# A change to a kernel

A Trainium2 kernel in Tile for eight cores. Each change is traced through the code before it is run; then its result is given, and at the end why.

## The inputs

From the reference program:

~~~python
kernel_name = 'mk_prb_d1_jaxref_r4_27c7b6'
~~~

The reference program's inputs, by name, type and shape, before any split over the cores:

~~~text
L0_attn_x: bfloat16 [4, 1024, 256]
L0_attn_W: bfloat16 [512, 256]
L0_ffn_Wq: bfloat16 [256, 256]
L0_ffn_Wk_c: bfloat16 [256, 64]
L0_ffn_Wv_c: bfloat16 [256, 64]
L0_ffn_Wk: bfloat16 [64, 256]
L0_ffn_Wv: bfloat16 [64, 256]
L0_ffn_Wo: bfloat16 [256, 256]
L0_ffn_W_shared_in: bfloat16 [256, 1024]
L0_ffn_W_shared_out: bfloat16 [512, 256]
L0_ffn_W1_shared: bfloat16 [256, 1024]
L0_ffn_W2_experts: bfloat16 [8, 512, 256]
L0_ffn_Wg_gate: bfloat16 [256, 2]
L0_ffn_We_gate: bfloat16 [256, 8]
L0_ffn_group_bias: bfloat16 [2]
L0_ffn_expert_bias: bfloat16 [8]
L0_ffn_norm1_w: bfloat16 [256]
L0_ffn_norm2_w: bfloat16 [256]
~~~

## The kernel

This version passes the check below. Parts that the changes do not touch are left out, as marked.

~~~python
import numpy as np
import concourse.bass as bass
import concourse.tile as tile
from concourse import mybir
BF = mybir.dt.bfloat16
HF = mybir.dt.float16
F32 = mybir.dt.float32
ALU = mybir.AluOpType
ACTF = mybir.ActivationFunctionType
AX = mybir.AxisListType
SHIFT2 = 30.0
LMIN, LMAX = 1e-30, 1e30
def input_shard_spec():
    return {"L0_attn_x": (("core_a", "core_b"), None, None)}
def _tables():
    inv = 1.0 / 10000.0 ** (np.arange(0, 16, 2, dtype=np.float64) / 16)
    pos = np.arange(1024, dtype=np.float64)
    ang = pos[:, None] * inv[None, :]
    sin, cos = np.sin(ang), np.cos(ang)
    c16 = np.repeat(cos, 2, axis=1).T
    sgn = np.where(np.arange(16) % 2 == 0, -1.0, 1.0)[:, None]
    s16 = np.repeat(sin, 2, axis=1).T * sgn
    tk, tq = [], []
    for h in range(2):
        own = np.concatenate([np.arange(128) + 128 * (2 * i + h) for i in range(4)])
        oth = np.concatenate([np.arange(128) + 128 * (2 * i + 1 - h) for i in range(4)])
        order = np.concatenate([own, oth])
        t = np.concatenate([c16[:, order], s16[:, order]], 0)
        tk.append(np.tile(t, (4, 1)))
        cs = np.stack([c16[:, own], s16[:, own]], 0) * 0.25
        tq.append(cs.reshape(2, 16, 4, 128).transpose(3, 2, 0, 1))
    tk = np.stack(tk).astype(np.float16)
    tq = np.stack(tq).astype(np.float16)
    k = np.arange(128)
    tri = (k[:, None] <= k[None, :]).astype(np.float16)
    msk = np.stack([np.stack([tri, np.full((128, 128), float(h))], 1) for h in range(2)]).astype(np.float16)
    return tk, tq, msk
def kernel(tc, ins, outs):
    nc = tc.nc
    out = outs[0]
    I = {k.replace("L0_", ""): v for k, v in ins.items()}
    tk_np, tq_np, msk_np = _tables()
    d_tk = nc.inline_tensor(tk_np, name="tabk")
    d_tq = nc.inline_tensor(tq_np, name="tabq")
    d_msk = nc.inline_tensor(msk_np, name="maskd")
    d_idh = nc.inline_tensor(np.eye(128, dtype=np.float16), name="ident16")
    d_idf = nc.inline_tensor(np.eye(128, dtype=np.float32), name="ident32")
    tl = (np.arange(4)[None, :] < np.arange(4)[:, None]).astype(np.float32)
    d_tl = nc.inline_tensor(np.broadcast_to(tl.reshape(1, 1, 16), (128, 2, 16)).copy(), name="trilow")
    from contextlib import ExitStack
    with ExitStack() as es:
        cst = es.enter_context(tc.sbuf_pool(name="cst", bufs=1))
        work = es.enter_context(tc.sbuf_pool(name="work", bufs=4))
        pp = es.enter_context(tc.sbuf_pool(name="pp", bufs=12))
        ps = es.enter_context(tc.psum_pool(name="ps", bufs=1))
        uid = [0]
        def at(off, shape, dt, nm):
            uid[0] += 1
            return ps.tile(shape, dt, offset=off, name=f"{nm}_{uid[0]}")
        def bank(b, shape, dt, nm):
            return at(2048 * b, shape, dt, nm)
        scr = cst.tile([128, 2], F32, name="scr")
        nc.vector.memset(scr[:], 1.0)
        nc.scalar.activation(scr[:, 0:1], scr[:, 0:1], ACTF.Sqrt)
        pid = nc.sync.partition_id()
        h = nc.sync.snap(pid % 2, min_val=0, max_val=1)
        ho = nc.sync.snap(1 - h, min_val=0, max_val=1)
        x = I["attn_x"][0].rearrange("(i t p) d -> t p i d", t=2, p=128)
        x_all = cst.tile([128, 8, 256], BF, name="x_all")
        nc.sync.dma_start(out=x_all[:, 0:4, :], in_=x[bass.ds(h, 1)].squeeze(0))
        nc.sync.dma_start(out=x_all[:, 4:8, :], in_=x[bass.ds(ho, 1)].squeeze(0))
        kp = lambda a: a.rearrange("(k p) c -> p k c", p=128)
        idh = cst.tile([128, 128], HF, name="idh")
        nc.scalar.dma_start(out=idh[:], in_=d_idh[:, :])
        wkvc = cst.tile([128, 2, 128], BF, name="wkvc")
        nc.scalar.dma_start(out=wkvc[:, :, 0:64], in_=kp(I["ffn_Wk_c"][:, :]))
        nc.scalar.dma_start(out=wkvc[:, :, 64:128], in_=kp(I["ffn_Wv_c"][:, :]))
        wk_n = cst.tile([64, 256], BF, name="wk_n")
        nc.scalar.dma_start(out=wk_n[:], in_=I["ffn_Wk"][:, :])
        wq = cst.tile([128, 2, 256], BF, name="wq")
        nc.scalar.dma_start(out=wq[:], in_=kp(I["ffn_Wq"][:, :]))
        tk = cst.tile([128, 1024], HF, name="tk")
        nc.sync.dma_start(out=tk[:], in_=d_tk[bass.ds(h, 1), :, :].squeeze(0))
        tq = cst.tile([128, 4, 2, 16], HF, name="tq")
        nc.sync.dma_start(out=tq[:], in_=d_tq[bass.ds(h, 1), :, :, :, :].squeeze(0))
        wv = cst.tile([128, 256], BF, name="wv")
        nc.vector.memset(wv[0:64, :], 0.0)
        nc.sync.dma_start(out=wv[64:128, :], in_=I["ffn_Wv"][:, :])
        msk = cst.tile([128, 2, 128], HF, name="msk")
        nc.sync.dma_start(out=msk[:], in_=d_msk[bass.ds(h, 1), :, :, :].squeeze(0))
        w_at = cst.tile([128, 4, 256], BF, name="w_at")
        nc.sync.dma_start(out=w_at[:], in_=kp(I["attn_W"][:, :]))
        wo = cst.tile([128, 4, 256], BF, name="wo")
        nc.gpsimd.memset(wo[:], 0.0)
        wo_d = I["ffn_Wo"][:, :].rearrange("(c j e) d -> j e c d", j=4, e=16)
        for j in range(4):
            nc.sync.dma_start(out=wo[32 * j:32 * j + 16, :, :], in_=wo_d[j])
        n1 = cst.tile([128, 256], BF, name="n1")
        nc.sync.dma_start(out=n1[:], in_=I["ffn_norm1_w"][:].partition_broadcast(128))
        n2 = cst.tile([128, 256], BF, name="n2")
        nc.sync.dma_start(out=n2[:], in_=I["ffn_norm2_w"][:].partition_broadcast(128))
        gw = cst.tile([128, 2, 10], BF, name="gw")
        nc.sync.dma_start(out=gw[:, :, 0:2], in_=kp(I["ffn_Wg_gate"][:, :]))
        nc.sync.dma_start(out=gw[:, :, 2:10], in_=kp(I["ffn_We_gate"][:, :]))
        gb = cst.tile([128, 10], BF, name="gb")
        nc.sync.dma_start(out=gb[:, 0:2], in_=I["ffn_group_bias"][:].partition_broadcast(128))
        nc.sync.dma_start(out=gb[:, 2:10], in_=I["ffn_expert_bias"][:].partition_broadcast(128))
        trl = cst.tile([128, 2, 16], F32, name="trl")
        nc.sync.dma_start(out=trl[:], in_=d_tl[:, :, :])
        win = cst.tile([128, 2, 2, 1024], BF, name="win")
        nc.sync.dma_start(out=win[:, :, 0, :], in_=kp(I["ffn_W_shared_in"][:, :]))
        nc.sync.dma_start(out=win[:, :, 1, :], in_=kp(I["ffn_W1_shared"][:, :]))
        wso = cst.tile([128, 4, 256], BF, name="wso")
        nc.sync.dma_start(out=wso[:], in_=kp(I["ffn_W_shared_out"][:, :]))
        w2 = cst.tile([128, 4, 8, 256], BF, name="w2")
        for e in range(8):
            nc.sync.dma_start(out=w2[:, :, e, :], in_=kp(I["ffn_W2_experts"][e]))
        V = cst.tile([128, 8, 16, 32], HF, name="V")
        nc.gpsimd.memset(V[:, :, :, 16:32].rearrange("p s h e -> p (s h) e"), 1.0)
        mh = cst.tile([128, 4], F32, name="mh")
        nc.gpsimd.memset(mh[:], -0.5)
        onesb = cst.tile([128, 1], BF, name="onesb")
        nc.vector.memset(onesb[:], 1.0)
        idb = cst.tile([128, 128], BF, name="idb")
        wkab = cst.tile([128, 16, 2, 16], BF, name="wkab")
        nc.vector.memset(wkab[64:128], 0.0)
        wkab_f = wkab[:].rearrange("p h t e -> p (h t e)")
        def prep():
            wk_v = wk_n[:].rearrange("p (h e) -> p h e", e=16)
            wk_s = wk_n[:].rearrange("p (h e t) -> p h e t", e=8, t=2)
            nc.gpsimd.tensor_copy(wkab[0:64, :, 0, :], wk_v)
            kd = wkab[0:64, :, 1, :].rearrange("p h (e t) -> p h e t", t=2)
            nc.gpsimd.tensor_copy(kd[:, :, :, 0], wk_s[:, :, :, 1])
            nc.gpsimd.tensor_copy(kd[:, :, :, 1], wk_s[:, :, :, 0])
            nc.gpsimd.tensor_copy(idb[:], idh[:])
            nc.gpsimd.tensor_scalar(n1s[:], n1[:], 16.0, None, op0=ALU.mult)
            nc.gpsimd.tensor_scalar(n2s[:], n2[:], 16.0, None, op0=ALU.mult)
        def rsqrt(o, i, eps, n):
            t = work.tile([128, n], F32, name=f"rt{n}")
            nc.gpsimd.tensor_scalar(t[:], i, eps, None, op0=ALU.add)
            nc.gpsimd.tensor_tensor(o, t[:], mh[:, 0:n], op=ALU.pow)
        xn = cst.tile([128, 8, 256], HF, name="xn")
        xnT = cst.tile([128, 2, 1024], HF, name="xnT")
        mv = cst.tile([128, 8, 2], F32, name="mv")
        sd = cst.tile([128, 8], F32, name="sd")
        rs = cst.tile([128, 8], F32, name="rs")
        nb = cst.tile([128, 8], F32, name="nb")
        kvcT = cst.tile([128, 1024], HF, name="kvcT")
        kT = [cst.tile([128, 1024], HF, name=f"kT{c}") for c in range(4)]
        qT = [cst.tile([128, 4, 128], HF, name=f"qT{t}") for t in range(4)]
        li1 = cst.tile([128, 4], F32, name="li1")
        linv = cst.tile([128, 17, 4], F32, name="linv")
        n1s = cst.tile([128, 256], F32, name="n1s")
        n2s = cst.tile([128, 256], F32, name="n2s")
        base = cst.tile([128, 4, 256], F32, name="base")
        w1T = cst.tile([128, 2, 256], BF, name="w1T")
        GT = cst.tile([128, 2, 512], HF, name="GT")
        oT1 = cst.tile([128, 2, 512], BF, name="oT1")
        P1 = [cst.tile([128, 2, (4 - j) * 128], BF, name=f"P1_{j}") for j in range(4)]
        res = cst.tile([128, 4, 256], BF, name="res")
        ons = [cst.tile([128, 4, 32], HF, name=f"on{i}") for i in range(4)]
        for o in ons:
            nc.gpsimd.memset(o[:], 0.0)
        every = [cst.tile([128, 8, 256], BF, name=f"every{i}") for i in range(4)]
        okall = cst.tile([128, 8, 1], F32, name="okall")
        ones32 = cst.tile([128, 1], F32, name="ones32")
        nc.vector.memset(ones32[:], 1.0)
        flag = cst.tile([1, 1], mybir.dt.int32, name="flag")
        ces = ExitStack()
        cc = ces.enter_context(tc.collective(replica_groups=[list(range(8))], shared_outs=[e[:] for e in every] + [okall[:]], sems=5))
        ov_out = out.rearrange("b (i h p) d -> i p b h d", h=2, p=128)
        PE, ACT, DVE, POOL = "pe", "act", "dve", "pool"
        nodes = {}
        H = {}
        def N(name, eng, dur, deps, fn, prio=50, bank=None, free=None):
            nodes[name] = dict(name=name, eng=eng, dur=dur, deps=list(deps), fn=fn, prio=prio, bank=bank, free=free, order=len(nodes))
        cw = lambda cols: 0.5 * cols + 20
        def f_nb():
            nc.vector.scalar_tensor_tensor(nb[:], mv[:, :, 0], -1.0, rs[:], op0=ALU.mult, op1=ALU.mult)
        def f_xn(s):
            if s == 7:
                nc.scalar.activation(xn[:, s, :], x_all[:, s, :], ACTF.Identity, bias=nb[:, s:s + 1], scale=rs[:, s:s + 1])
            else:
                nc.vector.tensor_scalar(xn[:, s, :], x_all[:, s, :], mv[:, s, 0:1], rs[:, s:s + 1], op0=ALU.subtract, op1=ALU.mult)
        def f_tr(g, k, off):
            tp = H["tr", g, k] = at(off, [128, 4, 128], HF, "tp")
            for j in range(4):
                nc.tensor.transpose(tp[:, j, :], xn[:, 4 * g + j, k * 128:(k + 1) * 128], idh[:])
        def f_trc(g, k):
            dst = xnT[:, k, 512 * g:512 * g + 512]
            src = H["tr", g, k][:].rearrange("p a b -> p (a b)")
            if k == 0:
                nc.vector.tensor_copy(dst, src)
            else:
                nc.scalar.copy(dst, src)
        def f_kvc(g, off):
            p = H["kvc", g] = at(off, [128, 512], F32, "kvp")
            for k in range(2):
                nc.tensor.matmul(p[:], lhsT=wkvc[:, k, :], rhs=xnT[:, k, 512 * g:512 * g + 512], start=(k == 0), stop=(k == 1))
        def f_kvcc(g):
            nc.scalar.copy(kvcT[:, 512 * g:512 * g + 512], H["kvc", g][:])
        def f_kp(c, g, off):
            p = H["kp", c, g] = at(off, [128, 512], F32, "kp")
            nc.tensor.matmul(p[:], lhsT=wkab_f[:, c * 128:(c + 1) * 128], rhs=kvcT[:, 512 * g:512 * g + 512], start=True, stop=True)
        def f_km(c, g):
            nc.vector.tensor_mul(kT[c][:, 512 * g:512 * g + 512], H["kp", c, g][:], tk[:, 512 * g:512 * g + 512])
        def f_qp(t, off):
            p = H["qp", t] = at(off, [128, 256], F32, "qp")
            for k in range(2):
                nc.tensor.matmul(p[:], lhsT=xnT[:, k, t * 128:(t + 1) * 128], rhs=wq[:, k, :], start=(k == 0), stop=(k == 1))
        def f_qm(t, i):
            p = H["qp", t]
            bc = tq[:, t, i, :].unsqueeze(1).to_broadcast([128, 16, 16])
            if i == 0:
                qc = H["qc", t] = work.tile([128, 16, 16], HF, name="qc")
                nc.vector.tensor_mul(qc[:], p[:].rearrange("p (h e) -> p h e", e=16), bc)
            else:
                qs = H["qs", t] = work.tile([128, 16, 16], HF, name="qs")
                v4 = lambda a: a.rearrange("p h (e t) -> p h e t", t=2)
                nc.vector.tensor_mul(v4(qs[:]), p[:].rearrange("p (h e t) -> p h e t", e=8, t=2)[:, :, :, ::-1], v4(bc))
        def f_qa(t):
            qr = H["qr", t] = work.tile([128, 16, 2, 16], HF, name="qr")
            b2 = lambda a: a[:].unsqueeze(2).to_broadcast([128, 16, 2, 16])
            nc.vector.tensor_add(qr[:], b2(H["qc", t]), b2(H["qs", t]))
        def f_qx(t, off):
            p = H["qx", t] = at(off, [128, 4, 128], HF, "qx")
            for c in range(4):
                nc.tensor.transpose(p[:, c, :], H["qr", t][:, 4 * c:4 * c + 4, :, :].rearrange("p h d e -> p (h d e)"), idh[:])
        def f_qe(t):
            nc.vector.tensor_copy(qT[t][:], H["qx", t][:])
        def f_vp(s2, off):
            p = H["vp", s2] = at(off, [128, 2, 256], F32, "vp")
            for j in range(2):
                s = 2 * s2 + j
                nc.tensor.matmul(p[:, j, :], lhsT=kvcT[:, s * 128:(s + 1) * 128], rhs=wv[:], start=True, stop=True)
        def f_vc(s2):
            o = V[:, 2 * s2:2 * s2 + 2, :, 0:16].rearrange("p s h e -> p (s h) e")
            i = H["vp", s2][:].rearrange("p s (h e) -> p (s h) e", e=16)
            if s2 < 2:
                nc.scalar.copy(o, i)
            else:
                nc.vector.tensor_copy(o, i)
        def f_g(m, off):
            p = H["g", m] = at(off, [128, 512], F32, "gp")
            for k in range(2):
                nc.tensor.matmul(p[:], lhsT=w_at[:, k, m * 128:(m + 1) * 128], rhs=xnT[:, k, 0:512], start=(k == 0), stop=(k == 1))
        def f_gc(m):
            nc.vector.tensor_copy(GT[:, m, :], H["g", m][:])
        def f_w(off):
            tp = H["w"] = at(off, [128, 2, 2, 128], BF, "wtp")
            for m in range(2):
                for e in range(2):
                    nc.tensor.transpose(tp[:, m, e, :], w_at[:, 2 + e, m * 128:(m + 1) * 128], idb[:])
        def f_wc():
            nc.vector.tensor_copy(w1T[:], H["w"][:].rearrange("p m a b -> p m (a b)"))
        def f_s1(j, off):
            W = (4 - j) * 128
            sc = H["s1", j] = at(off[0], [128, 2, 512], F32, "sc1")
            for o in range(2):
                s = j + 4 * o
                for k in range(2):
                    nc.tensor.matmul(sc[:, o, 0:W], lhsT=xnT[:, k, s * 128:(s + 1) * 128], rhs=GT[:, k, j * 128:512], start=(k == 0), stop=(k == 1))
        def f_e1(j):
            nc.scalar.activation(P1[j][:], H["s1", j][:, :, 0:(4 - j) * 128], ACTF.Exp)
        def f_mk(j):
            nc.gpsimd.tensor_mul(P1[j][:, :, 0:128], P1[j][:, :, 0:128], msk[:])
        def f_o(m, q, off):
            p = H["o", m, q] = at(off, [128, 256], F32, "op")
            jm = 2 * q + 2
            for j in range(jm):
                lo = max(j, 2 * q)
                for o in range(2):
                    nc.tensor.matmul(p[:, (lo - 2 * q) * 128:256], lhsT=xn[:, j + 4 * o, m * 128:(m + 1) * 128],
                                     rhs=P1[j][:, o, (lo - j) * 128:(2 * q + 2 - j) * 128],
                                     start=(j == 0 and o == 0), stop=(j == jm - 1 and o == 1))
        def f_oc(m, q):
            nc.vector.tensor_copy(oT1[:, m, 256 * q:256 * q + 256], H["o", m, q][:])
        def f_l(off):
            p = H["l"] = at(off, [128, 4], F32, "lp")
            for i in range(4):
                for j in range(i + 1):
                    for o in range(2):
                        nc.tensor.matmul(p[:, i:i + 1], lhsT=P1[j][:, o, (i - j) * 128:(i - j + 1) * 128], rhs=onesb[:],
                                         start=(j == 0 and o == 0), stop=(j == i and o == 1))
        def f_lc():
            nc.vector.reciprocal(linv[:, 16, :], H["l"][:])
        def f_f(i, off):
            p = H["f", i] = at(off, [128, 256], F32, "fp")
            for m in range(2):
                nc.tensor.matmul(p[:], lhsT=oT1[:, m, i * 128:(i + 1) * 128], rhs=w1T[:, m, :], start=(m == 0), stop=(m == 1))
        def f_fc(i):
            nc.vector.scalar_tensor_tensor(base[:, i, :], H["f", i][:], linv[:, 16, i:i + 1], xn[:, i, :], op0=ALU.mult, op1=ALU.add)
        def f_fx(i):
            nc.gpsimd.tensor_add(base[:, i, :], base[:, i, :], x_all[:, i, :])
# ... lines 295 to 307 left out
        def f_e(n, jp):
            P = H["P", n, jp] = pp.tile([128, 2, 512], BF, name="P")
            nc.scalar.activation(P[:], H["s", n, jp][:], ACTF.Exp, bias=-SHIFT2)
        def f_pv(g, part, off):
            b, c = divmod(g, 4)
            if part == 0:
                H["pv", g] = at(off, [128, 128], F32, "pv")
            pv = H["pv", g]
            for s in range(4 * part, 4 * part + 4):
                n, u = 2 * g + s // 4, s % 4
                for j in range(4):
                    nc.tensor.matmul(pv[32 * j:32 * j + 32, :], lhsT=V[:, s, 4 * c + j, :],
                                     rhs=H["P", n, j // 2][:, j % 2, u * 128:(u + 1) * 128], start=(s == 0), stop=(s == 7),
                                     tile_position=(0, 32 * j))
        def f_t1(g):
            t = H["t1", g] = work.tile([128, 4, 32], F32, name="ot")
            nc.vector.transpose(t[:].rearrange("p a e -> p (a e)"), H["pv", g][:])
        def f_t2(g, k):
            b, c = divmod(g, 4)
            t, on = H["t1", g], ons[g % 4]
            if k == 0:
                nc.vector.reciprocal(linv[:, g, :], t[:, :, 16])
            elif k == 1:
                nc.vector.tensor_mul(on[:, :, 0:16], t[:, :, 0:16], linv[:, g, :].unsqueeze(2).to_broadcast([128, 4, 16]))
            else:
                if c == 0:
                    H["onT", b] = work.tile([128, 4, 128], HF, name="onT")
                nc.vector.transpose(H["onT", b][:, c, :], on[:].rearrange("p a e -> p (a e)"))
        def f_sa(t, off):
            p = H["sa", t] = at(off, [128, 256], F32, "sa")
            for c in range(4):
                nc.tensor.matmul(p[:], lhsT=H["onT", t][:, c, :], rhs=wo[:, c, :], start=(c == 0), stop=(c == 3))
        def f_y(t):
            y = H["y", t] = work.tile([128, 256], F32, name="y")
            nc.vector.tensor_add(y[:], H["sa", t][:], xn[:, t, :])
        def f_ss(t, src):
            ss = H["ss", src, t] = work.tile([128, 1], F32, name=f"ss{src}")
            sq = work.tile([128, 256], F32, name="sq")
            a = H[src, t]
            nc.vector.scalar_tensor_tensor(sq[:], a[:], 1.0, a[:], op0=ALU.mult, op1=ALU.mult, accum_out=ss[:])
        def f_rm(t, src):
            rr = H["rr", src, t] = work.tile([128, 1], F32, name=f"rr{src}")
            rsqrt(rr[:], H["ss", src, t][:], 256e-6, 1)
        def f_x1(t):
            x1 = H["x1", t] = work.tile([128, 256], HF, name="x1")
            nc.vector.scalar_tensor_tensor(x1[:], H["y", t][:], H["rr", "y", t][:], n1s[:], op0=ALU.mult, op1=ALU.mult)
        def f_xt(t, off):
            tp = H["xt", t] = at(off, [128, 2, 128], HF, "tp3")
            for k in range(2):
                nc.tensor.transpose(tp[:, k, :], H["x1", t][:, k * 128:(k + 1) * 128], idh[:])
        def f_xc(t):
            x1T = H["x1T", t] = work.tile([128, 2, 128], HF, name="x1T")
            nc.vector.tensor_copy(x1T[:], H["xt", t][:])
        def f_ga(t, off):
            p = H["ga", t] = at(off, [128, 10], F32, "gp2")
            for k in range(2):
                nc.tensor.matmul(p[:], lhsT=H["x1T", t][:, k, :], rhs=gw[:, k, :], start=(k == 0), stop=(k == 1))
        g3 = lambda a: a.rearrange("p (g e) -> p g e", g=2)
        def f_gA(t, k):
            if k == 0:
                H["lg", t] = work.tile([128, 10], F32, name="lg")
                nc.vector.tensor_add(H["lg", t][:], H["ga", t][:], gb[:])
            elif k == 1:
                H["mg", t] = work.tile([128, 2], F32, name="mg")
                nc.vector.tensor_reduce(H["mg", t][:], g3(H["lg", t][:, 2:10]), axis=AX.X, op=ALU.max)
            else:
                ev = H["ev", t] = work.tile([128, 10], F32, name="ev")
                nc.vector.tensor_sub(g3(ev[:, 0:8]), g3(H["lg", t][:, 2:10]), H["mg", t][:].unsqueeze(2).to_broadcast([128, 2, 4]))
        def f_gP(t):
            lg = H["lg", t]
            gd = H["gd", t] = work.tile([128, 2], F32, name="gd")
            nc.gpsimd.tensor_sub(gd[:, 0:1], lg[:, 0:1], lg[:, 1:2])
            nc.gpsimd.tensor_sub(gd[:, 1:2], lg[:, 1:2], lg[:, 0:1])
            gs = H["gs", t] = work.tile([128, 2], F32, name="gs")
            nc.gpsimd.tensor_scalar(gs[:, 0:1], gd[:, 0:1], 0.0, None, op0=ALU.is_ge)
            nc.gpsimd.tensor_scalar(gs[:, 1:2], gd[:, 1:2], 0.0, None, op0=ALU.is_gt)
        def f_gB(t):
            gd = H["gd", t]
            nc.vector.tensor_scalar(H["ev", t][:, 8:10], gd[:], gd[:, 0:1], gd[:, 1:2], op0=ALU.min, op1=ALU.min)
        def f_gX(t):
            ex = H["gex", t] = work.tile([128, 10], F32, name="ex")
            nc.scalar.activation(ex[:], H["ev", t][:], ACTF.Exp)
        def f_gC(t, k):
# ... lines 391 to 393 left out
            if k == 0:
                H["c1", t] = work.tile([128, 2, 4, 4], F32, name="c1")
                nc.vector.tensor_tensor(H["c1", t][:], b, a, op=ALU.is_gt)
            elif k == 1:
                H["c2", t] = work.tile([128, 2, 16], F32, name="c2")
# ... lines 399 to 404 left out
            else:
                rk = H["rk", t] = work.tile([128, 8], F32, name="rk")
                nc.vector.tensor_reduce(g3(rk[:]), H["c1", t][:], axis=AX.X, op=ALU.add)
        def f_gD(t, k):
            ex = H["gex", t]
            if k == 0:
                H["es", t] = work.tile([128, 2], F32, name="es_")
                nc.vector.tensor_reduce(H["es", t][:], g3(ex[:, 0:8]), axis=AX.X, op=ALU.add)
            elif k == 1:
                H["dn", t] = work.tile([128, 2], F32, name="dn")
                nc.vector.scalar_tensor_tensor(H["dn", t][:], ex[:, 8:10], 1.0, H["es", t][:], op0=ALU.add, op1=ALU.mult)
            elif k == 2:
                H["dr", t] = work.tile([128, 2], F32, name="dr")
                nc.vector.reciprocal(H["dr", t][:], H["dn", t][:])
            elif k == 3:
                H["gq", t] = work.tile([128, 2], F32, name="gq")
                nc.vector.scalar_tensor_tensor(H["gq", t][:], H["gs", t][:], 0.5, H["dr", t][:], op0=ALU.mult, op1=ALU.mult)
            elif k == 4:
                we = H["wp", t] = work.tile([128, 8], F32, name="wp")
                nc.vector.scalar_tensor_tensor(we[:], H["rk", t][:], 1.5, ex[:, 0:8], op0=ALU.is_lt, op1=ALU.mult)
            else:
                we = H["we", t] = work.tile([128, 8], F32, name="we")
                nc.vector.tensor_mul(g3(we[:]), g3(H["wp", t][:]), H["gq", t][:].unsqueeze(2).to_broadcast([128, 2, 4]))
        def f_in(t, m, ab, part, off):
            if part == 0:
                H["in", t, m, ab] = at(off, [128, 4, 128], F32, "hp")
            p = H["in", t, m, ab]
            for i in (2 * part, 2 * part + 1):
                for k in range(2):
                    nc.tensor.matmul(p[:, i, :], lhsT=win[:, k, m, ab * 512 + i * 128: ab * 512 + (i + 1) * 128], rhs=H["x1T", t][:, k, :],
                                     start=(k == 0), stop=(k == 1))
        def f_ta(t, m):
            th = H["th", t, m] = work.tile([128, 4, 128], F32, name="th")
            nc.scalar.activation(th[:], H["in", t, m, 0][:], ACTF.Tanh, scale=0.5)
        def f_ha(t, m):
            sl = H["sl", t, m] = work.tile([128, 4, 128], HF, name="sl")
            nc.vector.scalar_tensor_tensor(sl[:], H["th", t, m][:], 1.0, H["in", t, m, 0][:], op0=ALU.add, op1=ALU.mult)
        def f_hb(t, m):
            hT = H["hT", t, m] = work.tile([128, 4, 128], HF, name=f"hT{m}")
            nc.vector.tensor_mul(hT[:], H["sl", t, m][:], H["in", t, m, 1][:])
        def f_so(t, part, off):
            if part == 0:
                H["so", t] = at(off, [128, 256], F32, "so")
            for i in (2 * part, 2 * part + 1):
                nc.tensor.matmul(H["so", t][:], lhsT=H["hT", t, 0][:, i, :], rhs=wso[:, i, :], start=(i == 0), stop=(i == 3))
        def f_soc(t):
            acc = H["acc", t] = work.tile([128, 256], F32, name="acc")
            nc.vector.scalar_tensor_tensor(acc[:], H["so", t][:], 0.5, H["x1", t][:], op0=ALU.mult, op1=ALU.add)
        def f_ex(t, e0, part, off):
            if part == 0:
                H["ex", t, e0] = at(off, [128, 256], F32, "ep")
            for i in (2 * part, 2 * part + 1):
                nc.tensor.matmul(H["ex", t, e0][:], lhsT=H["hT", t, 1][:, i, :], rhs=w2[:, i, e0, :], start=(i == 0), stop=(i == 3))
        def f_exc(t, e0):
            acc = H["acc", t]
            nc.vector.scalar_tensor_tensor(acc[:], H["ex", t, e0][:], H["we", t][:, e0:e0 + 1], acc[:], op0=ALU.mult, op1=ALU.add)
        def f_exa(t, e0):
            tm = H["exa", t, e0] = work.tile([128, 256], F32, name="exa")
            nc.scalar.activation(tm[:], H["ex", t, e0][:], ACTF.Identity, scale=H["we", t][:, e0:e0 + 1])
        def f_exs(t, i):
            a = H["exa", t, 1] if i == 0 else H["accb", t]
            if i == 0:
                H["accb", t] = work.tile([128, 256], F32, name="accb")
            nc.gpsimd.tensor_add(H["accb", t][:], a[:], H["exa", t, 2 * i + 3][:])
        def f_acs(t):
            nc.vector.tensor_add(H["acc", t][:], H["acc", t][:], H["accb", t][:])
        def f_an(t):
            H["an", t] = work.tile([128, 256], F32, name="an")
            nc.vector.tensor_mul(H["an", t][:], H["acc", t][:], n2s[:])
        def f_sq(t):
            H["sq2", t] = work.tile([128, 1], F32, name="sq2")
            nc.scalar.activation(H["sq2", t][:], H["ss", "acc", t][:], ACTF.Sqrt, bias=256e-6)
        def f_rq(t):
            H["rr", "acc", t] = work.tile([128, 1], F32, name="rracc")
            nc.vector.reciprocal(H["rr", "acc", t][:], H["sq2", t][:])
        def f_fr(t):
            nc.vector.scalar_tensor_tensor(res[:, t, :], H["an", t][:], H["rr", "acc", t][:], base[:, t, :], op0=ALU.mult, op1=ALU.add)
        def f_tl():
            nc.scalar.activation(scr[:, 0:1], scr[:, 0:1], ACTF.Sqrt)
        def f_r1(t):
            acc = H["acc", t]
            if t < 3:
                nc.gpsimd.tensor_scalar(acc[:], acc[:], H["rr", "acc", t][:], None, op0=ALU.mult)
                nc.gpsimd.tensor_mul(acc[:], acc[:], n2s[:])
                nc.gpsimd.tensor_add(res[:, t, :], acc[:], base[:, t, :])
                return
            nc.vector.scalar_tensor_tensor(acc[:], acc[:], H["rr", "acc", t][:], n2s[:], op0=ALU.mult, op1=ALU.mult)
            nc.vector.tensor_add(res[:, t, :], acc[:], base[:, t, :])
        def f_bc(t):
            inc = cc.remote_dma_broadcast_einops(every[t][:], res[:, t, :], remote_sem=cc.sems[t], repeat="R p f -> S p R f")
            cc.wait_inc(cc.sems[t], inc, acquire=[every[t][:]])
            for b in range(4):
                nc.sync.dma_start(out=ov_out[t, :, b], in_=every[t][:, 2 * b:2 * b + 2, :])
        def f_ck(k):
            lv = linv[:].rearrange("p a b -> p (a b)")
            if k == 0:
                H["ok"] = work.tile([128, 68], F32, name="ok")
                nc.vector.tensor_scalar(H["ok"][:], lv, LMIN, None, op0=ALU.is_ge)
            elif k == 1:
                H["ok2"] = work.tile([128, 68], F32, name="ok2")
                nc.vector.scalar_tensor_tensor(H["ok2"][:], lv, LMAX, H["ok"][:], op0=ALU.is_le, op1=ALU.mult)
            else:
                H["okp"] = work.tile([128, 1], F32, name="okp")
                nc.vector.tensor_reduce(H["okp"][:], H["ok2"][:], axis=AX.X, op=ALU.min)
        def f_cb():
            inc = cc.remote_dma_broadcast_einops(okall[:], H["okp"][:], remote_sem=cc.sems[4], repeat="R p f -> S p R f")
            cc.wait_inc(cc.sems[4], inc, acquire=[okall[:]])
        def f_cr():
            H["okm"] = work.tile([128, 1], F32, name="okm")
            nc.vector.tensor_reduce(H["okm"][:], okall[:].rearrange("p r f -> p (r f)"), axis=AX.X, op=ALU.min)
        def f_cm(off):
            H["okc"] = at(off, [1, 1], F32, "okc")
            nc.tensor.matmul(H["okc"][:], lhsT=H["okm"][:], rhs=ones32[:], start=True, stop=True)
        def f_cf():
            nc.vector.tensor_copy(flag[:], H["okc"][:])
# ... lines 520 to 555 left out
        for j in range(4):
            W = (4 - j) * 128
# ... lines 558 to 598 left out
            def two(name, fn, deps, prio, dur=256 + 20):
                N(name, PE, dur, deps, F(fn, 0), prio=prio, bank="misc")
                N(name + ("b",), PE, dur, [name], F(fn, 1), prio=min(prio, 4), bank=name)
# ... lines 602 to 645 left out
        def schedule(T0, verbose=False):
            HOP = 200.0
            def hop(a, b):
                if a == b:
                    return {PE: 0.0, ACT: 60.0, DVE: 127.0, POOL: 92.0}[a]
                return {PE: 149.0, ACT: 170.0, DVE: 160.0, POOL: 155.0}[a] if b != PE else 197.0
            T = dict(T0)
# ... lines 653 to 663 left out
            def avail(k):
                early = tail[0] or k[0] in ("tr", "kvc", "vp") or (k[0] in ("qp", "qx", "kp") and k[1] == 0)
                return [(v, bb) for bb, v in misc.items() if bb not in own and (early or bb >= 6)]
# ... lines 667 to 754 left out
        with tc.manual_schedule(engines={mybir.EngineType.PE, mybir.EngineType.Activation, mybir.EngineType.DVE, mybir.EngineType.Pool}):
            aggr = []
            for s in (0, 1, 2, 3, 4, 5, 6):
                st = work.tile([128, 6], F32, name="st")
# ... lines 759 to 764 left out
            junk = cst.tile([128, 256], HF, name="junk")
            asum = cst.tile([128, 2, 2], F32, name="asum")
# ... lines 767 to 781 left out
        with tc.If(okv < 128):
            fb_off = [0]
            def nb_():
                fb_off[0] = (fb_off[0] + 1) % 4
                return 2048 * (4 + fb_off[0])
            fb_pair = [0]
            def np_():
                fb_pair[0] ^= 1
                return 4096 * fb_pair[0]
# ... lines 791 to 793 left out
            mk = work.tile([128, 2, 128], F32, name="y")
            mneg = work.tile([128, 2, 128], F32, name="sq")
            nc.vector.tensor_copy(mk[:], mkp[:])
            nc.vector.tensor_scalar(mneg[:], mk[:], 1.0, 1e30, op0=ALU.subtract, op1=ALU.mult)
            sm = cst.tile([128, 2, 512], F32, name="fsm")
            def row_exp(src, W):
                mx = work.tile([128, 1], F32, name="mx")
                nc.vector.tensor_reduce(mx[:], src, axis=AX.XY, op=ALU.max)
                nm = work.tile([128, 1], F32, name="nm")
                nc.vector.tensor_scalar(nm[:], mx[:], -1.0, None, op0=ALU.mult)
                P = pp.tile([128, 2, 512], BF, name="P")
                l = work.tile([128, 1], F32, name="fl")
                nc.scalar.activation(P[:, :, 0:W], src, ACTF.Exp, bias=nm[:], accum_out=l[:])
                PT = pp.tile([128, 2, 512], BF, name="P")
# ... lines 808 to 813 left out
            def fb_tile(t):
                onp = work.tile([128, 4, 4, 32], HF, name="sl")
                nc.vector.memset(onp[:], 0.0)
                for c in range(4):
                    for j in range(4):
# ... lines 819 to 822 left out
                        PT, _ = row_exp(sc[:], 512)
# ... lines 824 to 826 left out
                        li = work.tile([128, 1], F32, name="fli")
# ... lines 828 to 832 left out
                H["onT", t] = work.tile([128, 4, 128], HF, name="onT")
                nc.vector.tensor_copy(H["onT", t][:], tp[:])
                W = (t + 1) * 128
# ... lines 836 to 903 left out
~~~

## The check

Each version is built for the chip and then run in the instruction-level simulator with its race detector on. The run must end, and the outputs must be finite and agree with the reference within bounds. A version can fail by a data race, a semaphore race, a deadlock, NaN or inf, wrong values, a read of memory that it has not written, or a refusal by the build. The simulator fills memory that was never written with NaN and refuses most reads of bytes that still belong to an earlier tile. Tile gives a tile its slot at its first write; tiles of one tag take their slots in the order in which the code first writes them, while other ready work may be reordered; a deadlock over slots is found when the kernel is built.

## Change 1, to the kernel above

~~~diff
--- before.py
+++ after.py
@@ -8,7 +8,7 @@
 ALU = mybir.AluOpType
 ACTF = mybir.ActivationFunctionType
 AX = mybir.AxisListType
-SHIFT2 = 30.0
+SHIFT2 = 200.0
 LMIN, LMAX = 1e-30, 1e30
 def input_shard_spec():
     return {"L0_attn_x": (("core_a", "core_b"), None, None)}
~~~

### Trace

1. The diff has one hunk. `SHIFT2 = 30.0` becomes `SHIFT2 = 200.0`. The printed reader is `bias=-SHIFT2` in `f_e`, which fills `P` ([128, 2, 512] BF, a `pp` tag with 12 slots). No shape, bank, semaphore, tag or index changes.

2. Build and order. An ACTIVATE takes an immediate bias, and -200.0 is an ordinary fp32 number. The affine step computes `fma(x, scale, bias)` in fp32, and the activation table is still Exp. The instruction list of the main path is the same, so slots, banks and semaphores stay as they were. What can change is data, and any branch taken on data.

3. What does `P` hold? `nc.scalar.activation(P[:], H["s", n, jp][:], ACTF.Exp, bias=-SHIFT2)` gives exp(s-200). For s = 0 that is about 1.4e-87. The smallest fp32 subnormal is near 1.4e-45, or exp(-103). Any s below about 97 therefore yields 0 in fp32, and in bf16 too. `f_s` is left out. Its operands are kT and qT, built from normalised rows with the 0.25 factor in `cs`. The old shift of 30 kept every row sum inside 1e-30 to 1e30, which puts the log of a row's summed exp(s) between about -39 and 99. At a shift of 200 that log lies between about -239 and -101. Only a row at the extreme top could keep a subnormal, so nearly every row becomes zero.

4. First trip, g = 0. `f_pv` accumulates V times P with `start=(s == 0)` and `stop=(s == 7)`. V columns 16 to 31 are 1.0, so column 16 carries the row sum, which is 0. Columns 0 to 15 are 0 as well. `f_t1` transposes that into `t`.

5. `f_t2` with k = 0: `nc.vector.reciprocal(linv[:, g, :], t[:, :, 16])` takes 1/0, which is inf. With k = 1, `nc.vector.tensor_mul(on[:, :, 0:16], t[:, :, 0:16], linv...)` forms 0 times inf, which is NaN. A middle group g = 7 and the last group g = 15 go the same way, since every group uses the same shift.

6. Is the NaN stopped there? `f_t2` with k = 2 transposes `on` into `onT`. `f_sa` multiplies it by wo, so the sum over k is NaN, and `f_y` adds xn. The values ss, rr, x1, the gate and acc then follow. `f_fr` or `f_r1` writes `res`, and `f_bc` broadcasts `res[:, t, :]` to `every` on all eight cores and stores it to `out`. No clamp stands in the printed lines of that chain.

7. Does the guard catch it? `f_ck` compares `lv` with LMIN: inf is_ge 1e-30 is 1. Then `lv` is_le 1e30 is 0, and 0 times 1 is 0. The min over 68 entries is 0. `f_cb` shares it and `f_cr` takes the min over eight cores, giving 0 on the partitions concerned. `f_cm` sums over 128 partitions and `f_cf` copies the result to the int32 `flag`. That sum is below 128, so `with tc.If(okv < 128)` is taken. The values in this guard are finite apart from its input `linv`. All cores get the same decision because `okall` is broadcast.

8. Could the fallback repair the output? `row_exp` uses the row maximum: `bias=nm[:]` with `nm = -mx`, so its sum is at least about 1 and does not depend on SHIFT2. `fb_tile` writes fresh `onp` and `H["onT", t]`, not the NaN `ons`. Part of the row_exp body and most of fb_tile are left out, as is the tail that stores the result. The printed lines are consistent with a finite final output. The new constant would thus serve to force this branch.

9. Does that settle the check? A finite final `out` does not undo step 5. Inf is produced in `linv` and NaN in `on`, `res` and `every` before the branch starts. NaN also goes through a remote broadcast and a store to `out`. A run that faults on non-finite values on the way stops at the reciprocal or the multiply. The Trainium skill does not say how the simulator treats a NaN computed by an instruction, so this is the open point.

10. Other places. `linv[:, 16, :]` comes from `f_lc` and P1, whose `ACTF.Exp` has no shift, so `base` stays finite. The matmul and gate steps on NaN choose no address, so no out-of-bounds access follows. The waits in `f_bc` count increments, not data, so no hang follows.

11. Weighing. Certain on every schedule are an underflowed row sum, an inf reciprocal and NaN in the attention output. The guard then takes the fallback, which may well restore finite, right outputs. The forecast is a failure by inf or NaN on the way at `f_t2`, with a pass through the fallback as the main alternative.

Verdict before the run: it produces NaN or inf (chance of passing: 42 in 100).

### Result

The version produced NaN or inf.

~~~text
concourse.bass_interp.WorkerFailure: Worker process crashed during simulation: 1 (exit code 1), 2 (exit code 1), 3 (exit code 1), 4 (exit code 1), 5 (exit code 1), 6 (exit code 1), 7 (exit code 1), 8 (exit code 1)
Worker 1 raised bass_rust.NonfiniteError: linv_191 has 8192 nonfinite elements, 100%
(The other workers' errors are in this exception's `raised`, and on stderr.)
~~~

## Trying a fix

Step 5 found it: `linv_191` is `linv`, and 8192 is 128 × 4 × 16, the broadcast operand of the `tensor_mul` in `f_t2`, wholly infinite. The repair must keep the reciprocal finite yet above `LMAX`, so that `f_ck` still selects the fallback.

~~~diff
--- before.py
+++ after.py
@@ -327,5 +327,6 @@
             t, on = H["t1", g], ons[g % 4]
             if k == 0:
-                nc.vector.reciprocal(linv[:, g, :], t[:, :, 16])
+                nc.vector.tensor_scalar(linv[:, g, :], t[:, :, 16], 1e-35, None, op0=ALU.max)
+                nc.vector.reciprocal(linv[:, g, :], linv[:, g, :])
             elif k == 1:
                 nc.vector.tensor_mul(on[:, :, 0:16], t[:, :, 0:16], linv[:, g, :].unsqueeze(2).to_broadcast([128, 4, 16]))
~~~

A zero row sum becomes 1e-35 and its reciprocal about 1e35, finite in fp32. The product with zero is zero, so `on` and the later values stay finite. `f_ck` finds 1e35 above `LMAX`, and the fallback runs with its own row maximum. No tile is added, only one DVE instruction per group. The main risk is the fallback, largely left out, whose values, broadcasts or slots may hide a second fault. Chance of passing: 77 in 100.

The patched version passed the check.

The pass confirms that clamping the sum ends the nonfinite read, and it suggests that the fallback, forecast from partly left-out lines, supplies right outputs. It was not run on a chip. The patch removes the inf and NaN without extra ordering, but not the underflow: a clamped row carries no attention until the fallback replaces it. By the printed guard the fallback is selected with or without the clamp, so the patch in effect only quiets the check. `f_lc` has a like unclamped reciprocal, which this change does not touch.

## Why change 1 failed

The rule that decides the case comes from the message: a VectorE instruction that reads a nonfinite float operand ends the run, whatever a later branch would replace. At 30.0 the shifted exponentials were larger by a factor of e^170, and the pass of that version shows that no reciprocal was then infinite.

On a chip only the checker objects, as far as the printed code shows: an inf fails `is_le` `LMAX` and selects the fallback, though its final stores are left out and this was not run.

The trace in hindsight. Steps 3 to 5 decided it. Step 3 is false in "Only a row at the extreme top could keep a subnormal". `P` is bf16, whose smallest subnormal is about e^-92, so exp(s-200) rounds to zero below s of about 107; under the step's own ceiling of e^-101 no row keeps anything. Its claim that 30 kept every sum in range was a guess, since the pass alone does not exclude the fallback.

Step 9 left open whether a computed nonfinite value ends the run; the message settles that here the read of it does. Of "at the reciprocal or the multiply", the element count fits the multiply's broadcast read. The run stopped at that read, so the NaN of steps 5, 6, 9 and 11 was never formed in it. Step 8 rested on left-out lines; the patched version's pass supports it for a finite reciprocal above `LMAX`, while whether the fallback repairs the output after an inf was not run.

To carry over. When a change enlarges a constant exp shift, compute the shifted exponentials and their row sum in the dtype that stores them, and check that the reciprocal stays finite. A range guard with a fallback does not help where the checker stops at the first nonfinite operand before the branch.
